# A change to a kernel

A Trainium2 kernel in raw Bass. Each change is traced through the code before it is run; then its result is given, and at the end why.

## The inputs

From the reference program:

~~~python
kernel_name = 'mk_vit_tower_d2_tok_img1024_r4_bfb637'
~~~

The reference program's inputs, by name, type and shape:

~~~text
x: float32 [16, 96, 96, 3]
L0_tok_W_proj: float32 [256, 768]
L0_tok_b_proj: float32 [256]
L0_tok_pos_emb: float32 [36, 256]
L0_attn_W_kqv: float32 [768, 256]
L0_ffn_Wp1: float32 [256, 128]
L0_ffn_bp1: float32 [128]
L0_ffn_Wp2: float32 [128, 8]
L0_ffn_bp2: float32 [8]
L0_ffn_W1: float32 [8, 256, 512]
L0_ffn_b1: float32 [8, 512]
L0_ffn_W2: float32 [8, 512, 256]
L0_ffn_b2: float32 [8, 256]
L0_ffn_Wo: float32 [256, 256]
L0_ffn_bo: float32 [256]
L1_attn_qkv_w: float32 [256, 768]
L1_attn_qkv_b: float32 [768]
L1_attn_out_w: float32 [256, 256]
L1_attn_out_b: float32 [256]
L1_attn_w1: float32 [256, 1024]
L1_attn_b1: float32 [1024]
L1_attn_w2: float32 [1024, 256]
L1_attn_b2: float32 [256]
L1_attn_g1: float32 [256]
L1_attn_be1: float32 [256]
L1_attn_g2: float32 [256]
L1_attn_be2: float32 [256]
L1_ffn_gate_w: float32 [8, 256]
L1_ffn_experts_gate_up: float32 [8, 704, 256]
L1_ffn_experts_down: float32 [8, 256, 352]
L1_ffn_shared_gate_w: float32 [704, 256]
L1_ffn_shared_up_w: float32 [704, 256]
L1_ffn_shared_down_w: float32 [256, 704]
L1_ffn_shared_expert_gate_w: float32 [1, 256]
~~~

## The kernel

This version passes the check below. Parts that the changes do not touch are left out, as marked.

~~~python
from contextlib import ExitStack
import numpy as np
import concourse.bass as bass
from concourse import mybir
F32 = mybir.dt.float32
F32R = mybir.dt.float32r
U32 = mybir.dt.uint32
ALU = mybir.AluOpType
ACT = mybir.ActivationFunctionType
AX = mybir.AxisListType
IMGS, SEQ, EMB, PATCH = 16, 36, 256, 768
TOK = IMGS * SEQ
CH = EMB // 128
HALVES = 2
HT = TOK // HALVES
PAIRS = IMGS // 2
HPAIRS = PAIRS // HALVES
HEADS, HD = 16, 16
CHH = 128 // HD
SLOT = 64
PAD = SLOT - SEQ
KP = PATCH // 128
EXP, FFN = 8, 512
FC = FFN // 128
NAV = 128
DFF = 1024
DC = DFF // 128
# ... lines 28 to 34 stand in the diff
RC = HT // RT
ROUTE = EXP + 1
EPS = 1e-5
DEN_EPS = 1e-6
NEG = -1e30
COLS = {}
_at = 0
for _name, _n in (("b_proj", CH), ("pos", CH * SEQ), ("bp1", 1), ("bp2", EXP), ("bo", CH), ("bq", CH),
                  ("out_b", CH), ("b1", DC), ("b2", CH), ("g1", CH), ("be1", CH), ("g2", CH), ("be2", CH)):
# ... lines 44 to 53 left out
def tower(nc, patches, w_proj, w_kqv, cols, consts, wp1, wp2, w1x, b1x, w2x, b2x, wo,
          qkv_w, kv_b, out_w, ffn_w1, ffn_w2, route_w, moe_gu, moe_down, out):
    with ExitStack() as ctx:
        def sb(name, shape, dt=F32, where=ctx):
            return where.enter_context(nc.sbuf_tensor(name, shape, dt))
        def sem(name):
            return ctx.enter_context(nc.semaphore(name))
        gate_dram = nc.dram_tensor("gate_dram", (ROUTE, TOK), F32, kind="Internal").ap()
        ps = ctx.enter_context(nc.psum_tensor("ps", [128, 8, 512], F32))
# ... lines 63 to 66 left out
        xn = sb("xn", [128, CH, TOK + PAD])
        xs = sb("xs", [128, CH, TOK])
# ... lines 69 to 79 left out
        route_sb = sb("route_sb", [128, CH, ROUTE])
# ... lines 81 to 95 left out
        def col(name, a=0, n=1):
            return vec[:, COLS[name][0] + a:COLS[name][0] + a + n]
        def const(name):
            return cst[:, CONST[name][0]:CONST[name][1]]
        ident = const("ident")
# ... lines 101 to 103 left out
        with ExitStack() as reg:
            fw1 = sb("fw1", [128, CH, DFF], where=reg)
            fw2 = sb("fw2", [128, DC, EMB], where=reg)
            hid = sb("hid", [128, DC, HT], where=reg)
# ... lines 108 to 110 left out
        with ExitStack() as reg:
            hhi = sb("hhi", [128, 2, MC, TOK], F32R, where=reg)
            hlo = sb("hlo", [128, 2, MC, TOK], F32R, where=reg)
        holdC = sb("holdC", [128, 9216])
        with ExitStack() as reg:
            X = sb("X", [128, KP, TOK], where=reg)
# ... lines 117 to 128 left out
        with ExitStack() as reg:
            gate = sb("gate", [128, ROUTE, TOK], where=reg)
            xhi = sb("xhi", [128, CH, TOK], F32R, where=reg)
            xlo = sb("xlo", [128, CH, TOK], F32R, where=reg)
# ... lines 133 to 136 left out
        with ExitStack() as reg:
            guhi = sb("guhi", [128, 2, GU], F32R, where=reg)
            gulo = sb("gulo", [128, 2, GU], F32R, where=reg)
            dnhi = sb("dnhi", [128, 2, DOWN], F32R, where=reg)
            dnlo = sb("dnlo", [128, 2, DOWN], F32R, where=reg)
            guraw = sb("guraw", [128, 2, GU], where=reg)
            dnraw = sb("dnraw", [128, 2, DOWN], where=reg)
            sil = sb("sil", [128, 2, 2, HT], where=reg)
            prod = sb("prod", [128, 2, HT], where=reg)
            wrows = sb("wrows", [ROUTE, TOK], where=reg)
            rlog = sb("rlog", [ROUTE, TOK], where=reg)
# ... lines 148 to 157 left out
        S = {}
        for name in (
            "patch_in", "cols_in", "const_in", "kqv_in", "wp_in", "qkv_in", "wout_in", "wo_in", "kvb_in",
            "wp1_in", "wp2_in", "b1_in", "b2_in", "route_in", "w1a_in", "w2a_in", "fw_in",
            "setup", "act_setup", "pool_setup", "dve_step", "act_step", "pool_step",
            "tok_mm", "h_ready", "mean_mm", "centred", "squared", "var_mm", "rstd_ready", "normed",
            "qk_mm", "q_ready", "kx_dve", "kx_act", "v_mm", "v_ready",
            "score_mm", "biased", "row_max", "shifted", "exped", "prob_ready", "prob_mm", "pT_ready", "pv_mm", "attn_added",
            "p1_mm", "p1_act", "p2_mm", "p2_logit", "p2_exp", "pick_ready", "hot_mm", "hot_ready",
            "w1_copied", "w2_copied", "f1_mm", "f1_gelu", "f1_t", "f1_T_ready", "f2_mm", "f2_ready", "f2_t", "r_ready",
# ... lines 168 to 180 stand in the diff
        rmx = sb("rmx", [RT, HALVES, RC, 8])
        rix = sb("rix", [RT, HALVES, RC, 8], U32)
        rixf = sb("rixf", [RT, HALVES, RC, 8])
        rsum = sb("rsum", [RT, HALVES, RC])
        rm2 = sb("rm2", [RT, HALVES, RC, EXP])
        def half(t):
            return slice(t * HT, (t + 1) * HT)
# ... lines 188 to 193 left out
        def _(sp):
            sp.dma_start(cst[:, :], consts).then_inc(S["const_in"], 16)
            sp.dma_start(vec[:, :], cols).then_inc(S["cols_in"], 16)
            sp.dma_start(wp[:, :, :], w_proj).then_inc(S["wp_in"], 16)
            sp.dma_start(X[:, :, :], patches).then_inc(S["patch_in"], 16)
            sp.dma_start(kqv[:, :, :], w_kqv).then_inc(S["kqv_in"], 16)
            sp.dma_start(w1a[:, :, :, :], w1x).then_inc(S["w1a_in"], 16)
            sp.dma_start(w2a[:, :, :, :], w2x).then_inc(S["w2a_in"], 16)
            sp.dma_start(wo_sb[:, :, :], wo).then_inc(S["wo_in"], 16)
            sp.wait_ge(S["score_mm"], PAIRS)
            sp.dma_start(qkv[:, :, :], qkv_w).then_inc(S["qkv_in"], 16)
            sp.dma_start(kvb[:, :], kv_b.partition_broadcast(128)).then_inc(S["kvb_in"], 16)
            sp.dma_start(wout[:, :, :], out_w).then_inc(S["wout_in"], 16)
            sp.dma_start(fw1[:, :, :], ffn_w1).then_inc(S["fw_in"], 16)
            sp.dma_start(fw2[:, :, :], ffn_w2).then_inc(S["fw_in"], 16)
            sp.wait_ge(S["w1_copied"], IMGS)
            sp.wait_ge(S["w2_copied"], IMGS)
            for e in range(BLOCKS):
                if e >= 2:
                    sp.wait_ge(S["w_hi"], 3 * (e - 1))
                    sp.wait_ge(S["w_lo"], 3 * (e - 1))
                sp.dma_start(guraw[:, e % 2, :], moe_gu[e]).then_inc(raw_in[e % 2], 16)
# ... lines 216 to 222 stand in the diff
        def _(pool):
            pool.dma_start(wp1_sb[:, :, :], wp1).then_inc(S["wp1_in"], 16)
            pool.dma_start(wp2_sb[:, :], wp2).then_inc(S["wp2_in"], 16)
            pool.dma_start(b1_sb[:, :], b1x).then_inc(S["b1_in"], 16)
            pool.dma_start(b2_sb[:, :], b2x).then_inc(S["b2_in"], 16)
            pool.dma_start(route_sb[:, :, :], route_w).then_inc(S["route_in"], 16)
            pool.memset(eps[:, :], EPS).then_inc(S["pool_setup"], 1)
            pool.memset(xn[:, :, TOK:], 0.0).then_inc(S["pool_setup"], 1)
# ... lines 231 to 234 left out
            for p in range(PAIRS):
                pool.wait_ge(S["row_max"], p + 1)
                s = sc[:, p % 2, :].rearrange("p (h k) -> p h k", k=SEQ)
                pool.tensor_tensor(s, s, top[:, p % 2, :].unsqueeze(2).to_broadcast([128, HEADS, SEQ]),
                                   ALU.subtract).then_inc(S["shifted"], 1)
            pool.wait_ge(S["f1_mm"], PAIRS)
            pool.wait_ge(S["f2_mm"], PAIRS)
            pool.memset(vx[:, :, :, 128:], 1.0).then_inc(S["pool_setup"], 1)
            pool.memset(xp[:, :, :], 0.0).then_inc(S["pool_setup"], 1)
            pool.wait_ge(S["w_rows"], HALVES)
# ... lines 245 to 262 stand in the diff
            steps = [0]
            def link(ins):
                steps[0] += 1
                ins.then_inc(S["act_step"], 1)
                act.wait_ge(S["act_step"], steps[0])
            def square(k, t):
                n = HALVES * k + t
                act.wait_ge(S["centred"], n + 1)
                act.activation(sq[:, :, half(t)], xc[:, :, half(t)], ACT.Square).then_inc(S["squared"], 1)
            def inverse_root(k, t):
                n = HALVES * k + t
                act.wait_ge(S["var_mm"], n + 1)
                link(act.activation(rstd[:, half(t)], ps[:, 4 * t + 1, 0:HT], ACT.Ln, bias=eps[:, :]))
                act.activation(rstd[:, half(t)], rstd[:, half(t)], ACT.Exp, scale=-0.5).then_inc(S["rstd_ready"], 1)
            def norm(k):
                for t in range(HALVES):
                    square(k, t)
                for t in range(HALVES):
                    inverse_root(k, t)
# ... lines 282 to 285 left out
            for t in range(HALVES):
                act.wait_ge(S["qk_mm"], 2 * t + 1)
                act.activation(q[:, :, half(t)], ps[:, 4 * t + 2:4 * t + 4, 0:HT], ACT.Copy,
                               scale=float(EMB) ** -0.5).then_inc(S["q_ready"], 1)
                act.wait_ge(S["qk_mm"], 2 * t + 2)
                for g in range(CHH):
                    last = act.activation(kx[:, t, 1, g, :], ps[:, 4 * t + 1, 0:HT], ACT.Copy,
                                          scale=const("head")[:, g:g + 1])
                last.then_inc(S["kx_act"], 1)
            act.wait_ge(S["pool_setup"], 5)
            for t in range(HALVES):
                act.wait_ge(S["v_mm"], t + 1)
                for b in range(2):
                    for o in range(2):
                        i0 = 8 * t + 4 * b
                        src = ps[64 * o:64 * o + 64, 4 * t + 2 + b, :].rearrange("p (i d) -> p i d", d=HD)
# ... lines 302 to 305 left out
            def turned_probs(p):
# ... lines 307 to 309 left out
                src = ps[:, 4:6, :].rearrange("p b (j i s) -> p (b j) i s", j=4, i=2)
# ... lines 311 to 313 left out
            for p in range(PAIRS + 2):
                if p >= 2:
                    turned_probs(p - 2)
                if p < PAIRS:
                    act.wait_ge(S["shifted"], p + 1)
                    act.activation(sc[:, p % 2, :], sc[:, p % 2, :], ACT.Exp).then_inc(S["exped"], 1)
            norm(1)
            for t in range(HALVES):
                act.wait_ge(S["p1_mm"], t + 1)
                act.activation(act8[:, t, :], ps[:, 4 * t, 0:8], ACT.Gelu, bias=col("bp1")).then_inc(S["p1_act"], 1)
# ... lines 324 to 327 left out
            def second_matrix(p):
                act.wait_ge(S["pick_ready"], p // HPAIRS + 1)
                if p >= 2:
                    act.wait_ge(S["f2_mm"], p - 1)
# ... lines 332 to 337 left out
            for p in range(PAIRS + 3):
                if p < PAIRS:
                    act.wait_ge(S["f1_mm"], p + 1)
                    if p >= 2:
                        act.wait_ge(S["f1_t"], p - 1)
                    act.activation(hg[:, p % 2, :], ps[:, p % 2, :], ACT.Gelu).then_inc(S["f1_gelu"], 1)
                if p >= 3:
                    act.wait_ge(S["f2_mm"], p - 2)
# ... lines 346 to 354 left out
            for t in range(HALVES):
# ... lines 356 to 359 left out
                act.activation(xs[:, :, half(t)], xs[:, :, half(t)], ACT.Exp).then_inc(S["lq_exp"], 1)
            for p in range(PAIRS + 3):
                if p < PAIRS:
                    act.wait_ge(S["k_min"], p + 1)
                    act.activation(ke[:, p % 2, 0:EMB], ke[:, p % 2, 0:EMB], ACT.Exp).then_inc(S["k_exp"], 1)
                if p >= 3:
                    act.wait_ge(S["y_t"], p - 2)
                    src = ps[:, 6 + (p - 3) % 2, 0:2 * 128].rearrange("p (c i s) -> p c i s", c=CH, i=2)
                    dst = yT[:, :, 2 * (p - 3) * SEQ:2 * (p - 2) * SEQ].rearrange("p c (i s) -> p c i s", i=2)
                    for c in range(CH):
# ... lines 370 to 425 stand in the diff
            def link(ins):
                steps[0] += 1
                ins.then_inc(S["dve_step"], 1)
                dve.wait_ge(S["dve_step"], steps[0])
            def centre(k, t, src):
                n = HALVES * k + t
                dve.wait_ge(S["mean_mm"], n + 1)
                mean = ps[:, 4 * t, 0:HT].unsqueeze(1).to_broadcast([128, CH, HT])
                dve.tensor_tensor(xc[:, :, half(t)], src[:, :, half(t)], mean, ALU.subtract).then_inc(S["centred"], 1)
            def scale(k, t, out_ap, gain=None):
                n = HALVES * k + t
                dve.wait_ge(S["rstd_ready"], n + 1)
                by = rstd[:, half(t)].unsqueeze(1).to_broadcast([128, CH, HT])
                dve.wait_ge(S["centred"], n + 1)
                if gain is None:
                    dve.tensor_tensor(out_ap[:, :, half(t)], xc[:, :, half(t)], by, ALU.mult)\
                       .then_inc(S["normed"], 1)
                else:
                    g, b = gain
                    link(dve.tensor_tensor(out_ap[:, :, half(t)], xc[:, :, half(t)], by, ALU.mult))
                    for c in range(CH):
# ... lines 447 to 452 stand in the diff
            for t in range(HALVES):
                dve.wait_ge(S["tok_mm"], t + 1)
                for c in range(CH):
                    pos = col("pos", c * SEQ, SEQ).unsqueeze(1).to_broadcast([128, HT // SEQ, SEQ])
                    dve.scalar_tensor_tensor(
                        out=h[:, c, half(t)].rearrange("p (i s) -> p i s", s=SEQ),
                        in0=ps[:, 4 * t + 2 + c, 0:HT].rearrange("p (i s) -> p i s", s=SEQ),
                        scalar=col("b_proj", c), in1=pos, op0=ALU.add, op1=ALU.add).then_inc(S["h_ready"], 1)
# ... lines 461 to 510 left out
            for t in range(HALVES):
# ... lines 512 to 514 left out
                dve.tensor_scalar(nmx[:, t:t + 1], mx8[:, t, 0:1], -1.0, None, ALU.mult).then_inc(S["p2_logit"], 1)
            for t in range(HALVES):
# ... lines 517 to 520 left out
                dve.max_index(pick[:, t, :], mx8[:, t, :], pr8[:, t, :]).then_inc(S["pick_ready"], 1)
                dve.wait_ge(S["pick_ready"], t + 1)
                link(dve.tensor_copy(pickf[:, t:t + 1], pick[:, t, 0:1]))
                dve.tensor_scalar(hot[:, t, :], const("iota")[0:8], pickf[:, t:t + 1], None, ALU.is_equal)\
# ... lines 525 to 531 left out
            for p in range(PAIRS + 4):
                if p < PAIRS:
                    dve.wait_ge(S["pick_ready"], p // HPAIRS + 1)
                    for i in range(2):
                        if i == 0 and p == 0:
                            dve.wait_ge(S["pv_mm"], PAIRS)
                        if i == 0 and p >= 2:
                            dve.wait_ge(S["f1_mm"], p - 1)
# ... lines 540 to 543 left out
                if 1 <= p <= PAIRS:
                    dve.wait_ge(S["f1_t"], p)
                    if p >= 3:
                        dve.wait_ge(S["f2_mm"], p - 2)
# ... lines 548 to 550 left out
                if p >= 4:
                    dve.wait_ge(S["f2_t"], p - 3)
                    src = ps[:, 6 + p % 2, 0:2 * 128].rearrange("p (c i s) -> p c i s", c=CH, i=2)
# ... lines 554 to 574 left out
            for t in range(HALVES):
                dve.wait_ge(S["normed"], 2 * HALVES + t + 1)
                centre(3, t, rT)
            for t in range(HALVES):
                scale(3, t, xn, ("g1", "be1"))
                dve.wait_ge(S["normed"], 3 * HALVES + t + 1)
# ... lines 581 to 599 left out
            def keys(p):
# ... lines 601 to 606 left out
                dve.tensor_tensor(kf[:, p % 2, 0:EMB], kv[:, 0:EMB], kvb[:, 0:EMB], ALU.add).then_inc(S["k_ready"], 1)
                dve.tensor_tensor(vx[:, p % 2, :, 0:128], kv[:, EMB:].rearrange("p (c n) -> p c n", c=CH),
                                  kvb[:, EMB:].rearrange("p (c n) -> p c n", c=CH), ALU.add).then_inc(S["v2_ready"], 1)
                dve.wait_ge(S["k_ready"], p + 1)
                dve.tensor_scalar(ke[:, p % 2, 0:EMB], kf[:, p % 2, 0:EMB], 0.0, None, ALU.min).then_inc(S["k_min"], 1)
            def keys_b(p):
                dve.wait_ge(S["k_exp"], p + 1)
                dve.scalar_tensor_tensor(out=kf[:, p % 2, 0:EMB], in0=kf[:, p % 2, 0:EMB], scalar=0.0,
                                         in1=ke[:, p % 2, 0:EMB], op0=ALU.max, op1=ALU.add).then_inc(S["kf_ready"], 1)
# ... lines 616 to 645 left out
            for t in range(HALVES):
                dve.wait_ge(S["out_mm"], t + 1)
                dve.tensor_tensor(xs[:, :, half(t)], xs[:, :, half(t)], ps[:, 4 * t + 2:4 * t + 4, 0:HT], ALU.add)\
                   .then_inc(S["x_ready"], 1)
            for t in range(HALVES):
                dve.wait_ge(S["x_ready"], t + 1)
                centre(4, t, xs)
            for t in range(HALVES):
                scale(4, t, xn, ("g2", "be2"))
            for t in range(HALVES):
# ... lines 656 to 745 stand in the diff
                for k in range(ks):
                    last = pe.matmul(ps[:, bank, 0:HT], w[:, k, 128 * m:128 * m + 128], x[:, k, half(t)],
                                     start=(k == 0), stop=(k == ks - 1))
                return last
            def mean(k, t, src):
                for c in range(CH):
                    last = pe.matmul(ps[:, 4 * t, 0:HT], ones_mean, src[:, c, half(t)], start=(c == 0),
                                     stop=(c == CH - 1))
                last.then_inc(S["mean_mm"], 1)
            def variance(k, t):
                pe.wait_ge(S["squared"], HALVES * k + t + 1)
                for c in range(CH):
                    last = pe.matmul(ps[:, 4 * t + 1, 0:HT], ones_mean, sq[:, c, half(t)], start=(c == 0),
                                     stop=(c == CH - 1))
                last.then_inc(S["var_mm"], 1)
# ... lines 761 to 773 left out
            for t in range(HALVES):
                pe.wait_ge(S["normed"], t + 1)
# ... lines 776 to 782 left out
            pe.wait_ge(S["normed"], HALVES)
# ... lines 784 to 839 left out
            for t in range(HALVES):
                pe.wait_ge(S["normed"], HALVES + t + 1)
# ... lines 842 to 850 left out
            for t in range(HALVES):
                pe.wait_ge(S["hot_ready"], t + 1)
                pe.transpose(ps[0:EXP, 4 * t, 16:24], hot[:, t, :], ident[0:8, 0:8]).then_inc(S["hot_mm"], 1)
# ... lines 854 to 856 left out
            def rows_up(p):
# ... lines 858 to 866 left out
                last.then_inc(S["f1_mm"], 1)
# ... lines 868 to 874 left out
            def rows_down(p):
# ... lines 876 to 886 left out
                last.then_inc(S["f2_mm"], 1)
# ... lines 888 to 904 left out
            pe.wait_ge(S["r_ready"], PAIRS)
# ... lines 906 to 914 left out
            for t in range(HALVES):
                pe.wait_ge(S["normed"], 2 * HALVES + t + 1)
# ... lines 917 to 920 left out
            for t in range(HALVES):
                pe.wait_ge(S["normed"], 3 * HALVES + t + 1)
# ... lines 923 to 977 left out
            pe.wait_ge(S["yT_ready"], PAIRS)
# ... lines 979 to 981 left out
                last.then_inc(S["out_mm"], 1)
            for t in range(HALVES):
                pe.wait_ge(S["x_ready"], t + 1)
                mean(4, t, xs)
# ... lines 986 to 1062 stand in the diff
    return np.ascontiguousarray(w.reshape(k // 128, 128, m).transpose(1, 0, 2))
def kernel(**inp):
    import concourse.bacc as bacc
    from concourse.bass_utils import run_bass_kernel_spmd
    a = {k: np.asarray(v) for k, v in inp.items()}
    side = 96 // 16
    x = a["x"].reshape(IMGS, side, 16, side, 16, 3).transpose(2, 4, 5, 0, 1, 3).reshape(PATCH, TOK)
    kqv = a["L0_attn_W_kqv"].T
# ... lines 1071 to 1092 left out
    alibi = np.where(rel[:, None, :] > 0, np.float32(NEG), slopes[None, :, None] * rel[:, None, :])
    both = np.zeros((128, HEADS * SEQ), np.float32)
    both[0:SEQ] = both[64:64 + SEQ] = alibi.reshape(SEQ, -1)
    fix("alibi", both)
    part = np.arange(128)[:, None] // HD
    fix("head", part == np.arange(CHH)[None])
    fix("block", np.concatenate([part == np.arange(128)[None] // HD, part == np.arange(CHH)[None]], 1))
    fix("iota", np.arange(EXP)[None])
    w1 = a["L0_ffn_W1"].reshape(EXP, CH, 128, FFN).transpose(2, 0, 1, 3)
# ... lines 1102 to 1111 stand in the diff
            down[e, :rows, m] = d[r0:r0 + rows]
    route = np.concatenate([a["L1_ffn_gate_w"], a["L1_ffn_shared_expert_gate_w"]], 0).T
    arrays = {
        "patches": wt(x), "w_proj": wt(a["L0_tok_W_proj"].T), "w_kqv": wt(np.concatenate([kqv[:, :2 * EMB], v], 1)),
        "cols": cols, "consts": consts, "wp1": wt(a["L0_ffn_Wp1"]), "wp2": a["L0_ffn_Wp2"],
# ... lines 1117 to 1119 left out
        "moe_gu": gu, "moe_down": down.reshape(BLOCKS, 128, DOWN),
# ... lines 1121 to 1129 left out
~~~

## The check

Each version is built for the chip and then run in the instruction-level simulator with its race detector on. The run must end, and the outputs must be finite and agree with the reference within bounds. A version can fail by a data race, a semaphore race, a deadlock, NaN or inf, wrong values, a read of memory that it has not written, or a refusal by the build. The simulator fills memory that was never written with NaN and refuses most reads of bytes that still belong to an earlier tile.

## Change 1, to the kernel above

~~~diff
--- before.py
+++ after.py
@@ -28,7 +28,9 @@
 MOE_I = 352
 MCH = [(0, 128), (128, 128), (256, 96)]
 MC = len(MCH)
-BLOCKS = EXP + 2
+SHARED = 2
+BLOCKS = SHARED + EXP
+STEPS = 2 * MC
 GU = CH * 2 * MOE_I
 DOWN = MC * EMB
 RT = 96
@@ -168,13 +170,14 @@
             "wo_mm", "ffn_added",
             "lq_mm", "slotted", "lq_min", "lq_relu", "lq_exp", "lq_ready", "kv_mm", "k_ready", "k_min", "k_exp", "kf_ready", "v2_ready", "state_mm", "state_ready",
             "y_mm", "y_ready", "y_t", "yT_ready", "out_mm", "x_ready",
-            "up_mm", "up_gelu", "ff_mm", "ff_added",
-            "x_hi", "x_lo", "r_mm", "r_copied", "r_t", "r_max", "r_exp", "r_w", "r_back", "w_rows", "gate_in", "gate_out",
-            "g_mm", "u_mm", "silu", "gated", "h_mul", "h_hi", "h_lo", "down_mm", "raw_used", "w_hi", "w_lo",
+            "up_mm", "up_gelu", "ff_k_mm", "ff_mm", "ff_added",
+            "x_hi", "x_lo", "r_mm", "r_copied", "r_t", "r_max", "r_exp", "r_w", "r_back", "w_rows", "gate_out", "shared_added",
+            "g_mm", "u_mm", "silu", "gated", "h_mul", "h_hi", "h_lo", "down_mm", "last_down", "w_hi", "w_lo",
             "moe_added", "stored",
         ):
             S[name] = sem(name)
         raw_in = [sem(f"raw_in{i}") for i in range(2)]
+        gate_in = [sem(f"gate_in{e}") for e in range(ROUTE)]
         rtok = sb("rtok", [RT, HALVES, RC, ROUTE])
         rex = sb("rex", [RT, HALVES, RC, ROUTE])
         rw = sb("rw", [RT, HALVES, RC, ROUTE])
@@ -216,7 +219,7 @@
                 sp.dma_start(dnraw[:, e % 2, 0:2 * EMB], moe_down[e, :, 0:2 * EMB]).then_inc(raw_in[e % 2], 16)
                 sp.dma_start(dnraw[0:96, e % 2, 2 * EMB:], moe_down[e, 0:96, 2 * EMB:]).then_inc(raw_in[e % 2], 16)
             for c in range(CH):
-                sp.wait_ge(S["moe_added"], HALVES * (c + 1))
+                sp.wait_ge(S["moe_added"], c + 1)
                 sp.dma_start(out[:, c, :], xs[:, c, :]).then_inc(S["stored"], 16)
             sp.wait_ge(S["stored"], 16 * CH)
         @block.gpsimd
@@ -245,18 +248,17 @@
             pool.wait_ge(S["f2_mm"], PAIRS)
             pool.dma_start(gate_dram, wrows[:, :]).then_inc(S["gate_out"], 16)
             pool.wait_ge(S["gate_out"], 16)
-            for e in range(ROUTE):
-                pool.dma_start(gate[:, e, :], gate_dram[e, :].partition_broadcast(128)).then_inc(S["gate_in"], 16)
-            pool.wait_ge(S["gate_in"], 16 * ROUTE)
-            n = 0
-            for e in range(BLOCKS):
+            for e in (0, EXP) + tuple(range(1, EXP)):
+                pool.dma_start(gate[:, e, :], gate_dram[e, :].partition_broadcast(128)).then_inc(gate_in[e], 16)
+            n = STEPS * SHARED
+            for e in range(SHARED, BLOCKS):
+                pool.wait_ge(gate_in[e - SHARED], 16)
                 for m, (_, rows) in enumerate(MCH):
                     for t in range(HALVES):
                         pool.wait_ge(S["silu"], n + 1)
-                        if n >= 2:
-                            pool.wait_ge(S["h_mul"], n - 1)
+                        pool.wait_ge(S["h_mul"], n - 1)
                         pool.tensor_tensor(sil[0:rows, 1, n % 2, :], sil[0:rows, 0, n % 2, :],
-                                           gate[0:rows, min(e, EXP), half(t)], ALU.mult).then_inc(S["gated"], 1)
+                                           gate[0:rows, e - SHARED, half(t)], ALU.mult).then_inc(S["gated"], 1)
                         n += 1
         @block.scalar
         def _(act):
@@ -370,56 +372,67 @@
                         last = act.activation(dst[:, c], src[:, c, :, 0:SEQ], ACT.Copy)
                     last.then_inc(S["yT_ready"], 1)
             norm(4)
-            for t in range(HALVES):
-                for m in range(DC):
-                    act.wait_ge(S["up_mm"], DC * t + m + 1)
-                    if t == 1 and m == 0:
-                        act.wait_ge(S["ff_mm"], 1)
-                    act.activation(hid[:, m, :], ps[:, 4 * t + m % 2, 0:HT], ACT.Gelu,
-                                   bias=col("b1", m)).then_inc(S["up_gelu"], 1)
+            def split_weights(e, part):
+                if part == 0:
+                    act.wait_ge(raw_in[e % 2], 48 * (e // 2 + 1))
+                    if e >= 2:
+                        act.wait_ge(S["down_mm"], e - 1)
+                rows = 96 if part == 2 else 128
+                hi, raw = ((guhi[:, e % 2, :], guraw[:, e % 2, :]),
+                           (dnhi[:, e % 2, 0:2 * EMB], dnraw[:, e % 2, 0:2 * EMB]),
+                           (dnhi[0:96, e % 2, 2 * EMB:], dnraw[0:96, e % 2, 2 * EMB:]))[part]
+                act.activation(hi, raw, ACT.Copy).then_inc(S["w_hi"], 1)
+            for s in range(HALVES * DC):
+                t, m = s // DC, s % DC
+                act.wait_ge(S["up_mm"], s + 1)
+                if t == 1:
+                    act.wait_ge(S["ff_k_mm"], s - DC + 1)
+                act.activation(hid[:, m, :], ps[:, 4 * t + m % 2, 0:HT], ACT.Gelu,
+                               bias=col("b1", m)).then_inc(S["up_gelu"], 1)
+                if 1 <= s <= 3:
+                    split_weights(0, s - 1)
+                if s == DC + 4:
+                    square(5, 0)
             act.preload_act_table_set("natural_log_exp_and_others")
-            norm(5)
-            for t in range(HALVES):
+            inverse_root(5, 0)
+            square(5, 1)
+            def copy_logits(t):
                 act.wait_ge(S["r_mm"], t + 1)
-                act.activation(rlog[:, half(t)], ps[0:ROUTE, 4 * t, 0:HT], ACT.Copy).then_inc(S["r_copied"], 1)
-            for t in range(HALVES):
-                act.wait_ge(S["r_max"], t + 1)
-                act.activation(rex[:, t, :, :], rtok[:, t, :, :], ACT.Exp).then_inc(S["r_exp"], 1)
-            for t in range(HALVES):
-                act.wait_ge(S["r_back"], t + 1)
-                act.activation(wrows[:, half(t)], ps[0:ROUTE, 4 * t + 2, 0:HT], ACT.Copy).then_inc(S["w_rows"], 1)
-            def split_weights(e):
-                act.wait_ge(raw_in[e % 2], 48 * (e // 2 + 1))
-                if e >= 2:
-                    act.wait_ge(S["down_mm"], e - 1)
-                act.activation(guhi[:, e % 2, :], guraw[:, e % 2, :], ACT.Copy).then_inc(S["w_hi"], 1)
-                act.activation(dnhi[:, e % 2, 0:2 * EMB], dnraw[:, e % 2, 0:2 * EMB], ACT.Copy).then_inc(S["w_hi"], 1)
-                act.activation(dnhi[0:96, e % 2, 2 * EMB:], dnraw[0:96, e % 2, 2 * EMB:], ACT.Copy)\
-                   .then_inc(S["w_hi"], 1)
-            split_weights(0)
+                act.activation(rlog[:, half(t)], ps[0:ROUTE, 6 + t, 0:HT], ACT.Copy).then_inc(S["r_copied"], 1)
+            copy_logits(0)
+            inverse_root(5, 1)
             def high_part(n):
-                e, m, t = n // (2 * MC), n // 2 % MC, n % 2
+                e, m, t = n // STEPS, n // 2 % MC, n % 2
                 rows = MCH[m][1]
                 act.wait_ge(S["h_mul"], n + 1)
                 if e >= 2 and m == 0 and t == 0:
                     act.wait_ge(S["down_mm"], e - 1)
                 act.activation(hhi[0:rows, e % 2, m, half(t)], prod[0:rows, n % 2, :], ACT.Copy)\
                    .then_inc(S["h_hi"], 1)
-            n = 0
-            for e in range(BLOCKS):
-                for m, (_, rows) in enumerate(MCH):
-                    for t in range(HALVES):
-                        act.wait_ge(S["g_mm"], n + 1)
-                        if n >= 2:
-                            act.wait_ge(S["gated"], n - 1)
-                        act.activation(sil[0:rows, 0, n % 2, :], ps[0:rows, 4 + 2 * (n % 2), 0:HT], ACT.Silu)\
-                           .then_inc(S["silu"], 1)
-                        if n >= 1:
-                            high_part(n - 1)
-                        n += 1
-                    if m == 1 and e + 1 < BLOCKS:
-                        split_weights(e + 1)
-            high_part(n - 1)
+            for n in range(STEPS * BLOCKS):
+                e, m, t = n // STEPS, n // 2 % MC, n % 2
+                rows = MCH[m][1]
+                act.wait_ge(S["g_mm"], n + 1)
+                if 2 <= n < STEPS * SHARED + 2:
+                    act.wait_ge(S["h_mul"], n - 1)
+                if n >= STEPS * SHARED + 2:
+                    act.wait_ge(S["gated"], n - STEPS * SHARED - 1)
+                act.activation(sil[0:rows, 0, n % 2, :], ps[0:rows, 2 * (n % 2), 0:HT], ACT.Silu)\
+                   .then_inc(S["silu"], 1)
+                if n >= 1:
+                    high_part(n - 1)
+                if n == 0:
+                    copy_logits(1)
+                if n == 2:
+                    act.wait_ge(S["r_max"], 1)
+                    act.activation(rex[:, :, :, :], rtok[:, :, :, :], ACT.Exp).then_inc(S["r_exp"], 1)
+                if n == 6:
+                    for u in range(HALVES):
+                        act.wait_ge(S["r_back"], u + 1)
+                        act.activation(wrows[:, half(u)], ps[0:ROUTE, 6 + u, 0:HT], ACT.Copy).then_inc(S["w_rows"], 1)
+                if e + 1 < BLOCKS and 2 <= n % STEPS <= 4:
+                    split_weights(e + 1, n % STEPS - 2)
+            high_part(STEPS * BLOCKS - 1)
         @block.vector
         def _(dve):
             steps = [0]
@@ -447,6 +460,12 @@
                         last = dve.tensor_scalar(out_ap[:, c, half(t)], out_ap[:, c, half(t)], col(g, c), col(b, c),
                                                  ALU.mult, ALU.add)
                     last.then_inc(S["normed"], 1)
+            def split_tokens(t):
+                dve.wait_ge(S["normed"], 5 * HALVES + t + 1)
+                dve.tensor_copy(xhi[:, :, half(t)], xn[:, :, half(t)]).then_inc(S["x_hi"], 1)
+                dve.wait_ge(S["x_hi"], t + 1)
+                dve.tensor_tensor(xlo[:, :, half(t)], xn[:, :, half(t)], xhi[:, :, half(t)].bitcast(F32),
+                                  ALU.subtract).then_inc(S["x_lo"], 1)
             dve.wait_ge(S["cols_in"], 16)
             dve.wait_ge(S["const_in"], 16)
             dve.tensor_scalar(bo3[:, :], col("bo", 0, CH), 0.3, None, ALU.mult).then_inc(S["setup"], 1)
@@ -656,90 +675,106 @@
                 for c in range(CH):
                     link(dve.scalar_tensor_tensor(out=h[:, c, half(t)], in0=xs[:, c, half(t)], scalar=col("b2", c),
                                                   in1=h[:, c, half(t)], op0=ALU.add, op1=ALU.add))
+            def split_weights(e, part):
+                if e >= 2 and part == 0:
+                    dve.wait_ge(S["down_mm"], e - 1)
+                lo, hi, raw = (
+                    (gulo[:, e % 2, :], guhi[:, e % 2, :], guraw[:, e % 2, :]),
+                    (dnlo[:, e % 2, 0:2 * EMB], dnhi[:, e % 2, 0:2 * EMB], dnraw[:, e % 2, 0:2 * EMB]),
+                    (dnlo[0:96, e % 2, 2 * EMB:], dnhi[0:96, e % 2, 2 * EMB:], dnraw[0:96, e % 2, 2 * EMB:]))[part]
+                dve.wait_ge(S["w_hi"], 3 * e + part + 1)
+                dve.tensor_tensor(lo, raw, hi.bitcast(F32), ALU.subtract).then_inc(S["w_lo"], 1)
+            for part in range(3):
+                split_weights(0, part)
             for t in range(HALVES):
                 dve.wait_ge(S["ff_mm"], t + 1)
                 dve.tensor_tensor(h[:, :, half(t)], h[:, :, half(t)], ps[:, 4 * t + 2:4 * t + 4, 0:HT], ALU.add)\
                    .then_inc(S["ff_added"], 1)
-            for t in range(HALVES):
                 dve.wait_ge(S["ff_added"], t + 1)
                 centre(5, t, h)
-            for t in range(HALVES):
-                scale(5, t, xn)
-                dve.wait_ge(S["normed"], 5 * HALVES + t + 1)
-                dve.wait_ge(S["f1_mm"], PAIRS)
-                dve.wait_ge(S["f2_mm"], PAIRS)
-                dve.tensor_copy(xhi[:, :, half(t)], xn[:, :, half(t)]).then_inc(S["x_hi"], 1)
-                dve.wait_ge(S["x_hi"], t + 1)
-                dve.tensor_tensor(xlo[:, :, half(t)], xn[:, :, half(t)], xhi[:, :, half(t)].bitcast(F32),
-                                  ALU.subtract).then_inc(S["x_lo"], 1)
-            for t in range(HALVES):
-                dve.wait_ge(S["r_t"], t + 1)
-                src = ps[0:RT, 4 * t + 1, 0:RC * ROUTE].rearrange("p (c e) -> p c e", c=RC)
-                link(dve.tensor_reduce(rsum[:, t, :], src[:, :, 0:EXP], AX.X, ALU.max))
-                dve.tensor_tensor(rtok[:, t, :, 0:EXP], src[:, :, 0:EXP],
-                                  rsum[:, t, :].unsqueeze(2).to_broadcast([RT, RC, EXP]), ALU.subtract)
-                dve.tensor_scalar(rtok[:, t, :, EXP:], src[:, :, EXP:], -1.0, None, ALU.mult).then_inc(S["r_max"], 1)
-            for t in range(HALVES):
-                dve.wait_ge(S["r_exp"], t + 1)
-                link(dve.tensor_reduce(rsum[:, t, :], rex[:, t, :, 0:EXP], AX.X, ALU.add))
-                link(dve.reciprocal(rsum[:, t, :], rsum[:, t, :]))
-                link(dve.tensor_tensor(rex[:, t, :, 0:EXP], rex[:, t, :, 0:EXP],
-                                       rsum[:, t, :].unsqueeze(2).to_broadcast([RT, RC, EXP]), ALU.mult))
-                for c in range(RC):
+                if t == 1:
+                    continue
+                scale(5, 0, xn)
+                split_tokens(0)
+            scale(5, 1, xn)
+            split_tokens(1)
+            def router_max():
+                src = ps[0:RT, 4, 0:HALVES * RC * ROUTE].rearrange("p (t c e) -> p t c e", t=HALVES, c=RC)
+                dve.wait_ge(S["r_t"], 1)
+                link(dve.tensor_reduce(rsum[:, :, :], src[:, :, :, 0:EXP], AX.X, ALU.max))
+                link(dve.tensor_tensor(rtok[:, :, :, 0:EXP], src[:, :, :, 0:EXP],
+                                       rsum[:, :, :].unsqueeze(3).to_broadcast([RT, HALVES, RC, EXP]), ALU.subtract))
+                dve.tensor_scalar(rtok[:, :, :, EXP:], src[:, :, :, EXP:], -1.0, None, ALU.mult)\
+                   .then_inc(S["r_max"], 1)
+            def router_probs():
+                dve.wait_ge(S["r_exp"], 1)
+                link(dve.tensor_reduce(rsum[:, :, :], rex[:, :, :, 0:EXP], AX.X, ALU.add))
+                link(dve.reciprocal(rsum[:, :, :], rsum[:, :, :]))
+                link(dve.tensor_tensor(rex[:, :, :, 0:EXP], rex[:, :, :, 0:EXP],
+                                       rsum[:, :, :].unsqueeze(3).to_broadcast([RT, HALVES, RC, EXP]), ALU.mult))
+                link(dve.tensor_scalar(rw[:, :, :, EXP:], rex[:, :, :, EXP:], 1.0, None, ALU.add))
+                link(dve.reciprocal(rw[:, :, :, EXP:], rw[:, :, :, EXP:]))
+            def router_top():
+                cells = [(t, c) for t in range(HALVES) for c in range(RC)]
+                for t, c in cells:
                     last = dve.max(rmx[:, t, c, :], rex[:, t, c, 0:EXP])
                 link(last)
-                for c in range(RC):
+                for t, c in cells:
                     last = dve.max_index(rix[:, t, c, :], rmx[:, t, c, :], rex[:, t, c, 0:EXP])
                 link(last)
-                link(dve.tensor_copy(rixf[:, t, :, :], rix[:, t, :, :]))
-                for c in range(RC):
-                    dve.tensor_scalar(rm2[:, t, c, :], const("iota")[0:RT], rixf[:, t, c, 1:2], None, ALU.is_equal)
-                    last = dve.tensor_scalar(rw[:, t, c, 0:EXP], const("iota")[0:RT], rixf[:, t, c, 0:1], None,
-                                             ALU.is_equal)
-                link(last)
-                link(dve.tensor_tensor(rm2[:, t, :, :], rm2[:, t, :, :], rw[:, t, :, 0:EXP], ALU.add))
-                link(dve.tensor_tensor(rw[:, t, :, 0:EXP], rm2[:, t, :, :], rex[:, t, :, 0:EXP], ALU.mult))
-                link(dve.tensor_scalar(rw[:, t, :, EXP:], rex[:, t, :, EXP:], 1.0, None, ALU.add))
-                dve.reciprocal(rw[:, t, :, EXP:], rw[:, t, :, EXP:]).then_inc(S["r_w"], 1)
-            def split_weights(e):
-                if e >= 2:
-                    dve.wait_ge(S["down_mm"], e - 1)
-                for n, (lo, hi, raw) in enumerate((
-                        (gulo[:, e % 2, :], guhi[:, e % 2, :], guraw[:, e % 2, :]),
-                        (dnlo[:, e % 2, 0:2 * EMB], dnhi[:, e % 2, 0:2 * EMB], dnraw[:, e % 2, 0:2 * EMB]),
-                        (dnlo[0:96, e % 2, 2 * EMB:], dnhi[0:96, e % 2, 2 * EMB:], dnraw[0:96, e % 2, 2 * EMB:]))):
-                    dve.wait_ge(S["w_hi"], 3 * e + n + 1)
-                    dve.tensor_tensor(lo, raw, hi.bitcast(F32), ALU.subtract).then_inc(S["w_lo"], 1)
-            split_weights(0)
+                link(dve.tensor_copy(rixf[:, :, :, :], rix[:, :, :, :]))
+            def router_weights():
+                full = [RT, HALVES, RC, EXP]
+                iota = const("iota")[0:RT].unsqueeze(1).unsqueeze(1).to_broadcast(full)
+                link(dve.tensor_tensor(rm2[:, :, :, :], iota, rixf[:, :, :, 1:2].to_broadcast(full), ALU.is_equal))
+                link(dve.tensor_tensor(rw[:, :, :, 0:EXP], iota, rixf[:, :, :, 0:1].to_broadcast(full), ALU.is_equal))
+                link(dve.tensor_tensor(rm2[:, :, :, :], rm2[:, :, :, :], rw[:, :, :, 0:EXP], ALU.add))
+                dve.tensor_tensor(rw[:, :, :, 0:EXP], rm2[:, :, :, :], rex[:, :, :, 0:EXP], ALU.mult)\
+                   .then_inc(S["r_w"], 1)
+            def add_shared():
+                dve.wait_ge(S["down_mm"], SHARED)
+                dve.wait_ge(gate_in[EXP], 16)
+                for t in range(HALVES):
+                    rows = ps[:, 4 + t:8:2, 0:HT]
+                    link(dve.tensor_tensor(xs[:, :, half(t)], rows, gate[:, EXP, half(t)].unsqueeze(1).to_broadcast(
+                        [128, CH, HT]), ALU.mult))
+                    last = dve.tensor_tensor(h[:, :, half(t)], h[:, :, half(t)], xs[:, :, half(t)], ALU.add)
+                last.then_inc(S["shared_added"], 1)
             def low_part(n):
-                e, m, t = n // (2 * MC), n // 2 % MC, n % 2
+                e, m, t = n // STEPS, n // 2 % MC, n % 2
                 rows = MCH[m][1]
                 dve.wait_ge(S["h_hi"], n + 1)
                 dve.tensor_tensor(hlo[0:rows, e % 2, m, half(t)], prod[0:rows, n % 2, :],
                                   hhi[0:rows, e % 2, m, half(t)].bitcast(F32), ALU.subtract)\
                    .then_inc(S["h_lo"], 1)
-            n = 0
-            for e in range(BLOCKS):
-                for m, (_, rows) in enumerate(MCH):
-                    for t in range(HALVES):
-                        dve.wait_ge(S["gated"], n + 1)
-                        dve.wait_ge(S["u_mm"], n + 1)
-                        if n >= 2:
-                            dve.wait_ge(S["h_hi"], n - 1)
-                            dve.wait_ge(S["h_lo"], n - 1)
-                        dve.tensor_tensor(prod[0:rows, n % 2, :], sil[0:rows, 1, n % 2, :],
-                                          ps[0:rows, 5 + 2 * (n % 2), 0:HT], ALU.mult).then_inc(S["h_mul"], 1)
-                        if n >= 1:
-                            low_part(n - 1)
-                        n += 1
-                    if m == 1 and e + 1 < BLOCKS:
-                        split_weights(e + 1)
-            low_part(n - 1)
+            between = {1: router_max, 3: router_probs, 4: router_top, 5: router_weights,
+                       STEPS * SHARED + 3: add_shared}
+            for n in range(STEPS * BLOCKS):
+                e, m, t = n // STEPS, n // 2 % MC, n % 2
+                rows = MCH[m][1]
+                if e < SHARED:
+                    dve.wait_ge(S["silu"], n + 1)
+                else:
+                    dve.wait_ge(S["gated"], n - STEPS * SHARED + 1)
+                dve.wait_ge(S["u_mm"], n + 1)
+                if n >= 2:
+                    dve.wait_ge(S["h_hi"], n - 1)
+                    dve.wait_ge(S["h_lo"], n - 1)
+                dve.tensor_tensor(prod[0:rows, n % 2, :], sil[0:rows, 0 if e < SHARED else 1, n % 2, :],
+                                  ps[0:rows, 1 + 2 * (n % 2), 0:HT], ALU.mult).then_inc(S["h_mul"], 1)
+                if n >= 1:
+                    low_part(n - 1)
+                if n in between:
+                    between[n]()
+                if e + 1 < BLOCKS and n % STEPS >= 3:
+                    split_weights(e + 1, n % STEPS - 3)
+            low_part(STEPS * BLOCKS - 1)
+            dve.wait_ge(S["shared_added"], 1)
             for c in range(CH):
-                for t in range(HALVES):
-                    dve.wait_ge(S["down_mm"], BLOCKS)
-                    dve.tensor_tensor(xs[:, c, half(t)], h[:, c, half(t)], ps[:, 2 * c + t, 0:HT], ALU.add)\
-                       .then_inc(S["moe_added"], 1)
+                dve.wait_ge(S["last_down"], c + 1)
+                dve.tensor_tensor(xs[:, c, :].rearrange("p (t n) -> p t n", t=HALVES),
+                                  h[:, c, :].rearrange("p (t n) -> p t n", t=HALVES),
+                                  ps[:, 4 + 2 * c:6 + 2 * c, 0:HT], ALU.add).then_inc(S["moe_added"], 1)
         @block.tensor
         def _(pe):
             def dense(bank, w, m, x, t, ks=CH):
@@ -986,77 +1021,97 @@
             for t in range(HALVES):
                 variance(4, t)
             pe.wait_ge(S["fw_in"], 32)
-            for t in range(HALVES):
-                pe.wait_ge(S["normed"], 4 * HALVES + t + 1)
-                for m in range(DC):
+            for s in range(HALVES * DC + 2):
+                if s < HALVES * DC:
+                    t, m = s // DC, s % DC
+                    if m == 0:
+                        pe.wait_ge(S["normed"], 4 * HALVES + t + 1)
                     if m >= 2:
-                        pe.wait_ge(S["up_gelu"], DC * t + m - 1)
+                        pe.wait_ge(S["up_gelu"], s - 1)
                     dense(4 * t + m % 2, fw1, m, xn, t).then_inc(S["up_mm"], 1)
-                pe.wait_ge(S["up_gelu"], DC * (t + 1))
-                for m in range(CH):
-                    for k in range(DC):
+                if s >= 2:
+                    t, k = (s - 2) // DC, (s - 2) % DC
+                    pe.wait_ge(S["up_gelu"], s - 1)
+                    for m in range(CH):
                         last = pe.matmul(ps[:, 4 * t + 2 + m, 0:HT], fw2[:, k, 128 * m:128 * m + 128], hid[:, k, :],
                                          start=(k == 0), stop=(k == DC - 1))
-                last.then_inc(S["ff_mm"], 1)
-            for t in range(HALVES):
-                pe.wait_ge(S["ff_added"], t + 1)
-                mean(5, t, h)
-            for t in range(HALVES):
-                variance(5, t)
-            pe.wait_ge(S["route_in"], 16)
-            for t in range(HALVES):
+                    if k == DC - 1:
+                        last.then_inc(S["ff_mm"], 1)
+                    else:
+                        last.then_inc(S["ff_k_mm"], 1)
+                if s == DC + 3:
+                    pe.wait_ge(S["ff_added"], 1)
+                    mean(5, 0, h)
+                if s == DC + 5:
+                    variance(5, 0)
+            def logits(t):
                 pe.wait_ge(S["normed"], 5 * HALVES + t + 1)
                 for k in range(CH):
-                    last = pe.matmul(ps[0:ROUTE, 4 * t, 0:HT], route_sb[:, k, :], xn[:, k, half(t)], start=(k == 0),
+                    last = pe.matmul(ps[0:ROUTE, 6 + t, 0:HT], route_sb[:, k, :], xn[:, k, half(t)], start=(k == 0),
                                      stop=(k == CH - 1))
                 last.then_inc(S["r_mm"], 1)
-            for t in range(HALVES):
-                pe.wait_ge(S["r_copied"], t + 1)
-                for c in range(RC):
-                    a = t * HT + RT * c
-                    last = pe.transpose(ps[0:RT, 4 * t + 1, ROUTE * c:ROUTE * c + ROUTE], rlog[:, a:a + RT],
+            def turn_logits():
+                pe.wait_ge(S["r_copied"], HALVES)
+                for c in range(HALVES * RC):
+                    last = pe.transpose(ps[0:RT, 4, ROUTE * c:ROUTE * c + ROUTE], rlog[:, RT * c:RT * c + RT],
                                         ident[0:ROUTE, 0:ROUTE])
                 last.then_inc(S["r_t"], 1)
-            for t in range(HALVES):
-                pe.wait_ge(S["r_w"], t + 1)
-                for c in range(RC):
-                    last = pe.transpose(ps[0:ROUTE, 4 * t + 2, RT * c:RT * c + RT], rw[:, t, c, :], ident[0:RT, 0:RT])
-                last.then_inc(S["r_back"], 1)
-            pe.wait_ge(S["w_rows"], HALVES)
-            pe.wait_ge(S["x_lo"], HALVES)
-            def exact(bank, rows, whi, wlo, xh, xl, first, final):
+            def turn_weights():
+                pe.wait_ge(S["r_w"], 1)
+                for t in range(HALVES):
+                    for c in range(RC):
+                        last = pe.transpose(ps[0:ROUTE, 6 + t, RT * c:RT * c + RT], rw[:, t, c, :],
+                                            ident[0:RT, 0:RT])
+                    last.then_inc(S["r_back"], 1)
+            pe.wait_ge(S["ff_added"], 2)
+            mean(5, 1, h)
+            pe.wait_ge(S["route_in"], 16)
+            logits(0)
+            variance(5, 1)
+            def exact(bank, whi, wlo, xh, xl, first, final):
                 pe.matmul(bank, whi, xh, start=first, stop=False)
                 pe.matmul(bank, wlo, xh, start=False, stop=False)
                 return pe.matmul(bank, whi, xl, start=False, stop=final)
             def down(e):
-                pe.wait_ge(S["h_lo"], 2 * MC * (e + 1))
+                pe.wait_ge(S["h_lo"], STEPS * (e + 1))
                 pe.wait_ge(S["w_lo"], 3 * (e + 1))
+                if e == 0:
+                    pe.wait_ge(S["w_rows"], HALVES)
+                if e == SHARED:
+                    pe.wait_ge(S["shared_added"], 1)
                 for c in range(CH):
                     for m, (_, rows) in enumerate(MCH):
                         o = EMB * m + 128 * c
                         for t in range(HALVES):
-                            last = exact(ps[:, 2 * c + t, 0:HT], 128, dnhi[0:rows, e % 2, o:o + 128],
+                            last = exact(ps[:, 4 + 2 * c + t, 0:HT], dnhi[0:rows, e % 2, o:o + 128],
                                          dnlo[0:rows, e % 2, o:o + 128], hhi[0:rows, e % 2, m, half(t)],
-                                         hlo[0:rows, e % 2, m, half(t)], e == 0 and m == 0,
-                                         e == BLOCKS - 1 and m == MC - 1)
-                last.then_inc(S["down_mm"], 1)
-            n = 0
-            for e in range(BLOCKS):
-                pe.wait_ge(S["w_lo"], 3 * e + 1)
-                for m, (r0, rows) in enumerate(MCH):
-                    for t in range(HALVES):
-                        if n >= 2:
-                            pe.wait_ge(S["h_mul"], n - 1)
-                        for u, done in enumerate(("g_mm", "u_mm")):
-                            for k in range(CH):
-                                o = 2 * MOE_I * k + MOE_I * u + r0
-                                last = exact(ps[0:rows, 4 + 2 * (n % 2) + u, 0:HT], rows, guhi[:, e % 2, o:o + rows],
-                                             gulo[:, e % 2, o:o + rows], xhi[:, k, half(t)], xlo[:, k, half(t)],
-                                             k == 0, k == CH - 1)
-                            last.then_inc(S[done], 1)
-                        n += 1
-                    if m == 0 and e >= 1:
-                        down(e - 1)
+                                         hlo[0:rows, e % 2, m, half(t)], e in (0, SHARED) and m == 0,
+                                         e in (SHARED - 1, BLOCKS - 1) and m == MC - 1)
+                    if e == BLOCKS - 1:
+                        last.then_inc(S["last_down"], 1)
+                if e < BLOCKS - 1:
+                    last.then_inc(S["down_mm"], 1)
+            between = {0: lambda: logits(1), 1: turn_logits, 6: turn_weights}
+            for n in range(STEPS * BLOCKS):
+                e, m, t = n // STEPS, n // 2 % MC, n % 2
+                r0, rows = MCH[m]
+                if n % STEPS == 0:
+                    pe.wait_ge(S["w_lo"], 3 * e + 1)
+                if n < HALVES:
+                    pe.wait_ge(S["x_lo"], n + 1)
+                if n >= 2:
+                    pe.wait_ge(S["h_mul"], n - 1)
+                for u, done in enumerate(("g_mm", "u_mm")):
+                    for k in range(CH):
+                        o = 2 * MOE_I * k + MOE_I * u + r0
+                        last = exact(ps[0:rows, 2 * (n % 2) + u, 0:HT], guhi[:, e % 2, o:o + rows],
+                                     gulo[:, e % 2, o:o + rows], xhi[:, k, half(t)], xlo[:, k, half(t)],
+                                     k == 0, k == CH - 1)
+                    last.then_inc(S[done], 1)
+                if n in between:
+                    between[n]()
+                if n % STEPS == 1 and e >= 1:
+                    down(e - 1)
             down(BLOCKS - 1)
 def wt(w):
     k, m = w.shape
@@ -1102,10 +1157,10 @@
     w2 = a["L0_ffn_W2"].reshape(EXP, FC, 128, EMB).transpose(2, 0, 1, 3)
     qkv = a["L1_attn_qkv_w"]
     sg, su, sd = (a["L1_ffn_shared_" + n + "_w"] for n in ("gate", "up", "down"))
-    gu = [a["L1_ffn_experts_gate_up"][e] for e in range(EXP)]
-    gu += [np.concatenate([sg[s:s + MOE_I], su[s:s + MOE_I]], 0) for s in (0, MOE_I)]
+    gu = [np.concatenate([sg[s:s + MOE_I], su[s:s + MOE_I]], 0) for s in (0, MOE_I)]
+    gu += [a["L1_ffn_experts_gate_up"][e] for e in range(EXP)]
     gu = np.stack([wt(g.T).reshape(128, GU) for g in gu])
-    dn = [a["L1_ffn_experts_down"][e].T for e in range(EXP)] + [sd.T[s:s + MOE_I] for s in (0, MOE_I)]
+    dn = [sd.T[s:s + MOE_I] for s in (0, MOE_I)] + [a["L1_ffn_experts_down"][e].T for e in range(EXP)]
     down = np.zeros((BLOCKS, 128, MC, EMB), np.float32)
     for e, d in enumerate(dn):
         for m, (r0, rows) in enumerate(MCH):
~~~

### Trace

1. Hunks in order.
 - Constants: `SHARED = 2`, `BLOCKS = 10` as before, `STEPS = 6`.
 - Semaphores: adds `ff_k_mm`, `shared_added`, `last_down` and nine `gate_in{e}`; drops `gate_in` and `raw_used`.
 - Sync queue: the store waits for `moe_added` c+1.
 - Pool: a semaphore per gate row; gating only from n=12.
 - ACT: weight split moved into the GELU loop; the norm is split per half; MoE PSUM becomes banks 0–3; no gate for shared blocks.
 - DVE: `split_tokens`, merged router steps, `add_shared`, a merged final add.
 - PE: up/down FFN pipelined; logits in banks 6/7, turned logits in 4; down in banks 4–7; `last_down`.
 - Host: the shared expert's weights move to blocks 0 and 1.

2. FFN pipeline. For t=1, does ACT overwrite `hid[:, m, :]` before PE reads it for t=0? The wait is `ff_k_mm >= s-DC+1`, which is 1 at s=8 and 8 at s=15. For t=0 only k=0..6 increment it, so it reaches 7; k=7 increments `ff_mm`. Value 8 comes from t=1,k=0 at PE s=10, after t=0,k=7. The Trainium skill states that matmuls start and complete in program order, so 8 does cover k=7. PE s=10 needs only `up_gelu >= 9`, and ACT s=8 has supplied that, so there is no cycle.

3. FFN banks. Up uses 0,1 then 4,5, with `up_gelu >= s-1` from m=2 on. At s=8, `normed >= 10` covers the readers of banks 4 and 5. `mean(5,0)` at s=11 writes bank 0, and `up_gelu >= 10` has passed. `variance(5,0)` at s=13 writes bank 1, also past its GELU readers. DVE reads 2,3 while PE accumulates in 6,7: no shared bank.

4. Is there a cycle around the early norm? ACT s=12 calls `square(5,0)` and needs `centred` 11. DVE gives that after `mean_mm` 11 (PE s=11, which needs `up_gelu` 10 and `ff_added` 1). DVE reaches `ff_added` after `split_weights(0, 0..2)`, fed by ACT s=1..3. PE s=13 waits for `squared` 11, and ACT s=12 needs only `up_mm` 13, already issued. The chain runs forward.

5. Second half. PE: `ff_added` 2, `mean(5,1)` in bank 4, `logits(0)` in bank 6, `variance(5,1)` in bank 5. `up_gelu >= 16` at s=17 frees 4 and 5; `ff_added` 2 frees 6 and 7. ACT: `inverse_root(5,0)`, `square(5,1)`, `copy_logits(0)`, `inverse_root(5,1)`. `logits(0)` needs `normed` 11, which DVE gives before its t=1 add. Every wait has a producer that does not wait back.

6. Removed DVE waits: `f1_mm` and `f2_mm` at PAIRS before `xhi`. The lost protection is for whatever shares xhi's bytes. DVE has by then passed `ff_mm >= 1`, incremented by PE after all of `rows_up` and `rows_down`, so PE's reads are ordered. The same argument covers the earlier `guhi` write: ACT s=1 has `up_mm` 2, issued after layer 1's attention and after `normed` 9. Lines 148–157 and 133–136 are left out, so the exact overlap is not visible.
 hhi/hlo follow fw1/fw2/hid in a closed region; `high_part(0)` waits `h_mul` 1, which follows `u_mm` 1, after every FFN matmul.

7. MoE start. n=0 writes banks 0,1 after `x_lo` 1, which follows `centre(5,0)` and `rstd_ready` 11. n=1 writes 2,3 after `x_lo` 2. `logits(1)` after n=0 writes bank 7; ACT at n=0 copies it. `turn_logits` after n=1 writes bank 4; `centre(5,1)` precedes `x_lo` 2. Columns 9·c, c=0..5, match `"(t c e)"` and `rlog[:, 96c:96c+96]`.

8. Router order. DVE n=1 makes `r_max`; ACT n=2 makes `r_exp`; DVE n=3,4,5 reach `r_w`; PE turns it after n=6 into 6/7, whose logits were read before `r_copied` 2; ACT n=6 copies it, giving `w_rows` 2. Is ACT n=2 stuck? It has done `high_part(1)`, and DVE n=1 needs `h_hi` 1 and `r_t` 1, both earlier. PE n=2..6 needs only `h_mul` up to 5 and `w_lo` 4, from DVE n=3 with ACT n=2's `w_hi` 4.
 Operands: the 4-D shapes are [96,2,3,8], with three free dimensions, and t,c merge by stride in rw and rtok. The iota broadcast is step 0. Dependent DVE operations carry `link`; `rw`'s gate column is linked before `r_w`.

9. Sil and prod slots. Shared n=2..13: ACT waits `h_mul` n-1, covering DVE's read of n-2. From n=14 it waits `gated` n-13: exactly item n-2, counting from 12. DVE waits `gated` n-11 from n=12. Pool waits `h_mul` n-1 before reusing `sil[1]`. At n=59: `gated` 46 for ACT, 48 for DVE, which Pool supplies as its 48th. PE's `h_mul` n-1 implies that both bank readers of n-2 ended.

10. Weight ring at a middle block, e=4. ACT n=26 splits block 5 part 0 after `down_mm` 4; PE's `down(3)` sits after n=25, before n=26's `g_mm`. `down(3)` needs `h_lo` 24 (DVE n=24) and `w_lo` 12 (DVE n=23). DVE parts run at n=27,28,29; PE n=30 waits `w_lo` 16. `high_part(24)` waits `down_mm` 3, made after n=19.

11. Down banks 4–7. `down(0)` after n=7 waits `w_rows` 2 and `h_lo` 6, so banks 4, 6 and 7 have been read; bank 5 was read before `rstd_ready` 12. `start` holds at e=0 and e=2 with m=0; each (c,t) owns one bank, so no group clears another.
 `down(1)` after n=13 gives `down_mm` 2; `add_shared` runs at DVE n=15 and needs `gate_in[8]`, the second gate DMA. `down(2)` after n=19 waits `shared_added`. PE n=16 needs `h_mul` 15 and n=17 `h_mul` 16, both incremented before DVE enters `add_shared`. `4+t:8:2` selects banks 4+t and 6+t, matching c.
 xs as scratch: its last use was the residual add into h, so the values are free.

12. End. `last_down` c+1 comes after all of c's matmuls for e=9; the c=0 add reads 4,5 while PE writes 6,7. `down_mm` ends at 9; its highest wait is 8. `moe_added` rises once per c. h is complete by `shared_added`: DVE is a strict FIFO and the later add carries the increment; `centre`-style code relies on explicit waits and here one is also present.

13. Host and counts. The shared matrices are blocks 0,1, and `gate[e - SHARED]` uses experts 0..7; row 8 multiplies the summed shared output, equal algebraically to gating each part. Printed names, `raw_in` and `gate_in` come to about 130 semaphores, below the 256 on the core, of which some are reserved.

14. Weighing. No cycle, bank clash or unwritten read follows from the printed lines. The riskiest new access is PE's reuse of banks 4–7 in `down(2)`, closed by `pe.wait_ge(S["shared_added"], 1)`; next is the earlier `guhi` write, whose neighbours are partly unseen. The forecast is that it passes.

Verdict before the run: it passes the check (chance of passing: 85 in 100).

### Result

The version passed the check.

## Why change 1 passed

A near version deadlocked:

~~~text
DeadlockException: Deadlock detected!
simulate(): machine quiescent with 43 timeline(s) still parked — deadlock:
  core 0 I-153: parked on SemWait { wait: SyncWait { sync_type: semaphore, id: 201, ant_name: Some("w_rows"), wait_mode: sem_ge_imm, wait_value: Some(2), wait_reg: None }, receive_overhead_ns: 8 }
  core 0 I-2108: parked on SemWait { wait: SyncWait { sync_type: semaphore, id: 213, ant_name: Some("w_hi"), wait_mode: sem_ge_imm, wait_value: Some(6), wait_reg: None }, receive_overhead_ns: 7 }
[cut]
~~~

From that version to this one:

~~~diff
--- before.py
+++ after.py
@@ -431,6 +431,6 @@
                         act.wait_ge(S["r_back"], u + 1)
                         act.activation(wrows[:, half(u)], ps[0:ROUTE, 6 + u, 0:HT], ACT.Copy).then_inc(S["w_rows"], 1)
-                if m >= 1 and e + 1 < BLOCKS and n % STEPS >= 3:
-                    split_weights(e + 1, n % STEPS - 3)
+                if e + 1 < BLOCKS and 2 <= n % STEPS <= 4:
+                    split_weights(e + 1, n % STEPS - 2)
             high_part(STEPS * BLOCKS - 1)
         @block.vector
@@ -676,14 +676,15 @@
                     link(dve.scalar_tensor_tensor(out=h[:, c, half(t)], in0=xs[:, c, half(t)], scalar=col("b2", c),
                                                   in1=h[:, c, half(t)], op0=ALU.add, op1=ALU.add))
-            def split_weights(e):
-                if e >= 2:
+            def split_weights(e, part):
+                if e >= 2 and part == 0:
                     dve.wait_ge(S["down_mm"], e - 1)
-                for n, (lo, hi, raw) in enumerate((
-                        (gulo[:, e % 2, :], guhi[:, e % 2, :], guraw[:, e % 2, :]),
-                        (dnlo[:, e % 2, 0:2 * EMB], dnhi[:, e % 2, 0:2 * EMB], dnraw[:, e % 2, 0:2 * EMB]),
-                        (dnlo[0:96, e % 2, 2 * EMB:], dnhi[0:96, e % 2, 2 * EMB:], dnraw[0:96, e % 2, 2 * EMB:]))):
-                    dve.wait_ge(S["w_hi"], 3 * e + n + 1)
-                    dve.tensor_tensor(lo, raw, hi.bitcast(F32), ALU.subtract).then_inc(S["w_lo"], 1)
-            split_weights(0)
+                lo, hi, raw = (
+                    (gulo[:, e % 2, :], guhi[:, e % 2, :], guraw[:, e % 2, :]),
+                    (dnlo[:, e % 2, 0:2 * EMB], dnhi[:, e % 2, 0:2 * EMB], dnraw[:, e % 2, 0:2 * EMB]),
+                    (dnlo[0:96, e % 2, 2 * EMB:], dnhi[0:96, e % 2, 2 * EMB:], dnraw[0:96, e % 2, 2 * EMB:]))[part]
+                dve.wait_ge(S["w_hi"], 3 * e + part + 1)
+                dve.tensor_tensor(lo, raw, hi.bitcast(F32), ALU.subtract).then_inc(S["w_lo"], 1)
+            for part in range(3):
+                split_weights(0, part)
             for t in range(HALVES):
                 dve.wait_ge(S["ff_mm"], t + 1)
@@ -766,6 +767,6 @@
                 if n in between:
                     between[n]()
-                if n % STEPS == 3 and e + 1 < BLOCKS:
-                    split_weights(e + 1)
+                if e + 1 < BLOCKS and n % STEPS >= 3:
+                    split_weights(e + 1, n % STEPS - 3)
             low_part(STEPS * BLOCKS - 1)
             dve.wait_ge(S["shared_added"], 1)
~~~

The near version broke in the handshake that splits each next weight block. ACT writes `w_hi` part by part and DVE waits for each part, while both also pass `h_mul` and `h_hi` between them every step.

In the near version ACT ran parts 0, 1, 2 at n = 3, 4, 5, but DVE ran all three at n = 3. There DVE waits `w_hi` 4, 5, then 6. ACT's third part at n = 5 comes after `high_part(4)`, which waits `h_mul` 5; DVE gives that only at n = 4, after the split. The cycle closes, and the message shows `w_hi` parked at 6: likely I-2108 is that DVE wait, though the Sync queue's wait before it loads block 3 is also on `w_hi` 6. I-153 on `w_rows` 2 is likely Pool, waiting for ACT's n = 6 copies, which are never reached.

In this version ACT uses `2 <= n % STEPS <= 4` and DVE `split_weights(e + 1, n % STEPS - 3)`. ACT's part 2 at n = 4 follows `high_part(3)`, which needs `h_mul` 4, incremented at DVE n = 3 before its split. DVE needs that part only at n = 5. ACT's part k thus sits one step before DVE's part k and needs nothing later than DVE has given.

The rule comes from the code: each queue runs in order, so a wait must not depend on an increment behind it.

On a chip. No chip run of this version is shown, and a pass in the simulator leaves that open.

The trace in hindsight. Steps 8 and 10 decided it, in part: step 8 closed part 0 ("`w_lo` 4, from DVE n=3 with ACT n=2's `w_hi` 4"). Step 10 placed parts 1 and 2 on DVE only, and neither was followed against `h_mul`; the near version hung at part 2.

Step 10, "`w_lo` 12 (DVE n=23)": block 3's last part is at n=17; n=23 gives 15. Step 4, "ACT s=12 needs only `up_mm` 13": it also waits `ff_k_mm` 5. Step 8, "PE n=2..6 needs only `h_mul` up to 5 and `w_lo` 4": `turn_weights` at n=6 also waits `r_w` 1. None changes the outcome.

Step 6 rested partly on left-out lines; the pass settles that doubt in the simulator.

To carry over. When one queue's work is split into parts spread over loop steps and another queue waits for each part, check for every part that the producer's earlier waits in that step need nothing the consumer gives only after its own wait.
